# Start of the midpoint phase: edge product moved into the first phase, input rows staged in the hub buffer, y stores split by quad, second list pass ordered behind the first phase

A Trainium2 kernel in Tile, reviewed for correctness before it was run.

## The reference

~~~python
import numpy as np
import jax
import jax.numpy as jnp
def _softmax(x, axis=-1):
    return jax.nn.softmax(x, axis=axis)
def _gelu(x):
    return jax.nn.gelu(x, approximate=True)
def _silu(x):
    return jax.nn.silu(x)
def _sigmoid(x):
    return jax.nn.sigmoid(x)
def _layernorm(x, axis=-1, eps=1e-5):
    m = jnp.mean(x, axis=axis, keepdims=True)
    v = jnp.var(x, axis=axis, keepdims=True)
    return (x - m) / jnp.sqrt(v + eps)
def _scatter_add(tgt, idx, src, axis=0):
    return tgt.at[idx].add(src)
def _segment_sum(src, seg, n):
    return jax.ops.segment_sum(src, seg, n)
kernel_name = 'mk_adj_preln_d2_adj_512_76e627'
def setup_inputs(seed: int = 0):
    np.random.seed(seed)
    _w = jnp.asarray
    def _rec_inputs():
        import jax
        import jax.numpy as jnp
        _gk = jax.random.key(seed)
        x = -2.928e-07 + 0.001 * jax.random.normal(jax.random.fold_in(_gk, 1), (4096, 512), jnp.float32)
        _w = (1.0 + jnp.arange(4096, dtype=jnp.float32)) ** -0.5
        _w = _w / _w.mean()
        _pij = jnp.clip(0.00195312 * _w[:, None] * _w[None, :], 0.0, 1.0)
        _a = jax.random.uniform(jax.random.fold_in(_gk, 2), (4096, 4096)) < _pij
        _a = jnp.logical_or(_a, jnp.eye(4096, dtype=bool))
        _af = _a.astype(jnp.float32)
        _af = _af * jax.random.uniform(jax.random.fold_in(_gk, 3), (4096, 4096), jnp.float32, 0.05, 0.00012207)
        adj = _af
        return x, adj
    x, adj = _rec_inputs()
    def _L0_gnn_setup():
        import jax, jax.numpy as jnp
        import numpy as np
        KAPPA = -1.0
        EPS = 1e-10
        N, D_IN, D_OUT = (8192, 512, 512)
        def _artan_k(x):
            sc = np.sqrt(-KAPPA)
            return jnp.arctanh(jnp.clip(sc * x, -1.0 + 1e-07, 1.0 - 1e-07)) / sc
        def _tan_k(x):
            sc = np.sqrt(-KAPPA)
            return jnp.tanh(sc * x) / sc
        def _clamp_abs(x, eps=EPS):
            return jnp.where(x >= 0, 1.0, -1.0) * jnp.maximum(jnp.abs(x), eps)
        def _norm(x):
            return jnp.sqrt(jnp.maximum(jnp.sum(x * x, axis=-1, keepdims=True), EPS * EPS))
        def mobius_matvec(W, x):
            x_norm = _norm(x)
            mx = x @ W
            mx_norm = _norm(mx)
            res = _tan_k(mx_norm / x_norm * _artan_k(x_norm)) * (mx / mx_norm)
            return jnp.where(mx_norm <= EPS, 0.0, res)
        def mobius_scalar_mul(r, x):
            x_norm = _norm(x)
            return _tan_k(r * _artan_k(x_norm)) * (x / x_norm)
        def weighted_midpoint_lincomb(A, X):
            gamma = jnp.maximum(2.0 / (1.0 + KAPPA * jnp.sum(X * X, axis=-1, keepdims=True)), 1e-15)
            denom = _clamp_abs(A @ (gamma - 1.0))
            nom = A @ (gamma * X)
            two_mean = nom / denom
            sq = jnp.sum(two_mean * two_mean, axis=-1, keepdims=True)
            a_mean = two_mean / (1.0 + jnp.sqrt(jnp.maximum(1.0 + KAPPA * sq, EPS)))
            alpha = jnp.sum(A, axis=-1, keepdims=True)
            return mobius_scalar_mul(alpha, a_mean)
        def logmap0(x):
            xn = _norm(x)
            return _artan_k(xn) * x / xn
        def expmap0(u):
            un = _norm(u)
            return _tan_k(un) * u / un
        key = jax.random.key(seed)
        k1, k2, k3 = jax.random.split(key, 3)
        X = jax.random.normal(k1, (N, D_IN), dtype=jnp.float32) * 0.001
        A_hat = jax.random.uniform(k2, (N, N), dtype=jnp.float32) / N
        W = jax.random.normal(k3, (D_IN, D_OUT), dtype=jnp.float32) * 0.01
        return {'X': X, 'A_hat': A_hat, 'W': W}
    _L0_gnn_all = _L0_gnn_setup()
    _L0_gnn_in = {k: v for k, v in _L0_gnn_all.items() if k in ('W', )}
    del _L0_gnn_all
    def _L1_gnn_setup():
        import jax, jax.numpy as jnp
        import numpy as np
        N = 8192
        D_IN = 512
        D_OUT = 512
        NEG_BIG = -9000000000000000.0
        key = jax.random.key(seed)
        kx, ka, kw, kb, kn, ke = jax.random.split(key, 6)
        x = jax.random.normal(kx, (N, D_IN), dtype=jnp.float32)
        adj = (jax.random.uniform(ka, (N, N)) > 0.9).astype(jnp.float32)
        stdv = 1.0 / np.sqrt(D_OUT)
        weight = jax.random.uniform(kw, (D_IN, D_OUT), minval=-stdv, maxval=stdv, dtype=jnp.float32)
        bias = jax.random.uniform(kb, (D_OUT,), minval=-stdv, maxval=stdv, dtype=jnp.float32)
        node_w = jax.random.uniform(kn, (D_IN, 1), minval=-1.0, maxval=1.0, dtype=jnp.float32)
        stdv_e = 1.0 / np.sqrt(D_IN)
        edge_w = jax.random.uniform(ke, (D_IN, D_IN), minval=-stdv_e, maxval=stdv_e, dtype=jnp.float32)
        return {'x': x, 'adj': adj, 'weight': weight, 'bias': bias, 'node_w': node_w, 'edge_w': edge_w}
    _L1_gnn_all = _L1_gnn_setup()
    _L1_gnn_in = {k: v for k, v in _L1_gnn_all.items() if k in ('weight', 'bias', 'node_w', 'edge_w', )}
    del _L1_gnn_all
    return {
        "x": x,
        "adj": adj,
        "L0_gnn_W": _L0_gnn_in["W"],
        "L1_gnn_weight": _L1_gnn_in["weight"],
        "L1_gnn_bias": _L1_gnn_in["bias"],
        "L1_gnn_node_w": _L1_gnn_in["node_w"],
        "L1_gnn_edge_w": _L1_gnn_in["edge_w"],
    }
def reference(x, adj, L0_gnn_W, L1_gnn_weight, L1_gnn_bias, L1_gnn_node_w, L1_gnn_edge_w):
    import jax
    import jax.numpy as jnp
    def _L0_gnn_ref(X, A_hat, W):
        import jax, jax.numpy as jnp
        import numpy as np
        KAPPA = -1.0
        EPS = 1e-10
        N, D_IN, D_OUT = (8192, 512, 512)
        def _artan_k(x):
            sc = np.sqrt(-KAPPA)
            return jnp.arctanh(jnp.clip(sc * x, -1.0 + 1e-07, 1.0 - 1e-07)) / sc
        def _tan_k(x):
            sc = np.sqrt(-KAPPA)
            return jnp.tanh(sc * x) / sc
        def _clamp_abs(x, eps=EPS):
            return jnp.where(x >= 0, 1.0, -1.0) * jnp.maximum(jnp.abs(x), eps)
        def _norm(x):
            return jnp.sqrt(jnp.maximum(jnp.sum(x * x, axis=-1, keepdims=True), EPS * EPS))
        def mobius_matvec(W, x):
            x_norm = _norm(x)
            mx = x @ W
            mx_norm = _norm(mx)
            res = _tan_k(mx_norm / x_norm * _artan_k(x_norm)) * (mx / mx_norm)
            return jnp.where(mx_norm <= EPS, 0.0, res)
        def mobius_scalar_mul(r, x):
            x_norm = _norm(x)
            return _tan_k(r * _artan_k(x_norm)) * (x / x_norm)
        def weighted_midpoint_lincomb(A, X):
            gamma = jnp.maximum(2.0 / (1.0 + KAPPA * jnp.sum(X * X, axis=-1, keepdims=True)), 1e-15)
            denom = _clamp_abs(A @ (gamma - 1.0))
            nom = A @ (gamma * X)
            two_mean = nom / denom
            sq = jnp.sum(two_mean * two_mean, axis=-1, keepdims=True)
            a_mean = two_mean / (1.0 + jnp.sqrt(jnp.maximum(1.0 + KAPPA * sq, EPS)))
            alpha = jnp.sum(A, axis=-1, keepdims=True)
            return mobius_scalar_mul(alpha, a_mean)
        def logmap0(x):
            xn = _norm(x)
            return _artan_k(xn) * x / xn
        def expmap0(u):
            un = _norm(u)
            return _tan_k(un) * u / un
        XW = mobius_matvec(W, X)
        AXW = weighted_midpoint_lincomb(A_hat, XW)
        return expmap0(jax.nn.relu(logmap0(AXW)))
    def _L1_gnn_ref(x, adj, weight, bias, node_w, edge_w):
        import jax, jax.numpy as jnp
        import numpy as np
        N = 8192
        D_IN = 512
        D_OUT = 512
        NEG_BIG = -9000000000000000.0
        node_att = jax.nn.softmax(x @ node_w, axis=0)
        h = x @ edge_w
        e = h @ h.T
        e = jnp.where(adj > 0, e, NEG_BIG)
        edge_att = jax.nn.softmax(e, axis=1)
        combined_att = node_att * edge_att
        support = x @ weight
        output = adj * combined_att @ support
        return output + bias
    h = jnp.maximum(_layernorm(x, axis=-1), 0.0)
    x = x + _L0_gnn_ref(h, adj, L0_gnn_W)
    h = jnp.maximum(_layernorm(x, axis=-1), 0.0)
    x = x + _L1_gnn_ref(h, adj, L1_gnn_weight, L1_gnn_bias, L1_gnn_node_w, L1_gnn_edge_w)
    return x
~~~

## The kernel before

This version passed the check below.

Parts that the change does not touch are left out, as marked.

~~~python
from itertools import cycle
from contextlib import ExitStack
import concourse.bass as bass
import concourse.tile as tile
from concourse import bass_isa, mybir
from concourse._compat import with_exitstack
from concourse.masks import make_identity
F32 = mybir.dt.float32
BF16 = mybir.dt.bfloat16
U32 = mybir.dt.uint32
I32 = mybir.dt.int32
AF = mybir.ActivationFunctionType
ALU = mybir.AluOpType
AX = mybir.AxisListType
PSUM = bass.MemoryType.PSUM
DRAM = bass.MemoryType.DRAM
P = 128
EPS = 1e-10
CLIP = 1.0 - 1e-7
LN_EPS = 1e-5
NEG_BIG = -9000000000000000.0
SEGMENTS = [0, 16, 8, 8, 7, 6, 6, 5] + [5] * 8 + [4] * 8 + [3] * 8
ROW_SLOTS = [0, 20, 14, 12, 11, 9, 9, 8, 8, 8, 6, 7, 6, 5, 5, 6, 5, 5, 5, 5, 5, 4, 5, 4] + [4] * 8
ROW_SUMS = 2
REST = 16
LIST_CAPS = (64, 24, 24, 24)
Z_MIN, Z_MAX = 1e-20, 1e30
E_MAX = 80.0
TINY = 1e-30
ATANH_CLIP = 8.317766166719343
# ... lines 31 to 33 left out
class RowMath:
    def __init__(self, nc, pool):
        self.nc, self.pool = nc, pool
    def tile(self, tag, T):
        W = T if T < 2 else -(-T // 8) * 8
        return self.pool.tile([P, W], F32, tag=f"{tag}{W}", name=tag)[:, :T]
    def sqrt(self, v, T):
        nc = self.nc
        s = self.tile("sq_s", T)
        nc.scalar.activation(s, v, AF.Sqrt)
        r = self.tile("sq_r", T)
        nc.vector.reciprocal(r, s)
        q = self.tile("sq_q", T)
        nc.vector.scalar_tensor_tensor(q, v, 0.5, r, ALU.mult, ALU.mult)
        o = self.tile("sq_o", T)
        nc.vector.scalar_tensor_tensor(o, s, 0.5, q, ALU.mult, ALU.add)
        return o
    def norm(self, sumsq, T):
        m = self.tile("nm", T)
        self.nc.vector.tensor_scalar(m, sumsq, EPS * EPS, None, ALU.max)
        return self.sqrt(m, T)
    def artanh_clipped(self, n, T):
        nc = self.nc
        z = self.tile("at_z", T)
        nc.vector.tensor_scalar(z, n, CLIP, None, ALU.min)
        d = self.tile("at_d", T)
        nc.vector.tensor_scalar(d, z, -1.0, 1.0, ALU.mult, ALU.add)
        nc.vector.reciprocal(d, d)
        q = self.tile("at_q", T)
        nc.vector.scalar_tensor_tensor(q, z, 1.0, d, ALU.add, ALU.mult)
        ln = self.tile("at_ln", T)
        nc.scalar.activation(ln, q, AF.Ln)
        z2 = self.tile("at_z2", T)
        nc.vector.tensor_mul(z2, z, z)
        p = self.tile("at_p", T)
        nc.vector.tensor_scalar(p, z2, 1.0 / 13.0, None, ALU.mult)
        for k in (11, 9, 7, 5, 3):
            pn = self.tile("at_p", T)
            nc.vector.scalar_tensor_tensor(pn, p, 1.0 / k, z2, ALU.add, ALU.mult)
            p = pn
        o = self.tile("at_o", T)
        nc.vector.scalar_tensor_tensor(o, p, 1.0, z, ALU.add, ALU.mult)
        large = self.tile("at_l", T)
        nc.vector.tensor_scalar(large, z, 0.25, None, ALU.is_ge)
        big = self.tile("at_big", T)
# ... lines 79 to 81 left out
    def tanh(self, v, T):
        o = self.tile("th", T)
        self.nc.scalar.activation(o, v, AF.Tanh)
        return o
    def mul(self, a, b, T, tag="ml"):
        o = self.tile(tag, T)
        self.nc.vector.tensor_mul(o, a, b)
        return o
    def recip(self, a, T, tag="rc"):
        o = self.tile(tag, T)
# ... lines 92 to 106 left out
):
    nc = tc.nc
    N, D = x.shape
    NT = N // P
    DC = D // P
    T4 = 4
    NG = NT // T4
    T2 = 2
    JB = 4
    CB = 512
    NCB = N // CB
    KC = CB // P
    AB = 1024
    LAG = 2
    const = ctx.enter_context(tc.tile_pool(name="const", bufs=1))
    res = ctx.enter_context(tc.tile_pool(name="res", bufs=1))
    wstack = ctx.enter_context(ExitStack())
    wpool = wstack.enter_context(tc.tile_pool(name="wpool", bufs=1, side="right"))
    small = ctx.enter_context(tc.tile_pool(name="small", bufs=4))
    psum = ctx.enter_context(tc.tile_pool(name="psum", bufs=1, space=PSUM))
    dram = ctx.enter_context(tc.tile_pool(name="dram", bufs=1, space=DRAM))
    def bank(tag, bufs):
        return psum.tile([P, CB], F32, tag=tag, name=tag, bufs=bufs)
# ... lines 130 to 133 left out
    def load_weight(tag, w):
        t = wpool.tile([P, DC, D], F32, tag=tag, name=tag)
        nc.sync.dma_start(t, w.rearrange("(c p) f -> p c f", p=P))
        return t
    ident = const.tile([P, P], F32, tag="ident", name="ident")
# ... lines 139 to 141 left out
    for g in range(NG):
        xt = res.tile([P, T4, D], F32, tag=f"x{g}", name=f"x{g}")
        nc.sync.dma_start(xt, x[g * T4 * P : (g + 1) * T4 * P, :].rearrange("(t p) d -> p t d", p=P))
        x_sb.append(xt)
    def layernorm(pool, xs, T, bufs):
        st = small.tile([P, T, nc.vector.BN_STATS_DIM], F32, tag=f"st{T}", name="st")
        mv = small.tile([P, T, nc.vector.BN_AGGR_DIM], F32, tag=f"mv{T}", name="mv")
# ... lines 149 to 154 left out
        z = pool.tile([P, T, D], F32, tag="z", name="z", bufs=bufs)
# ... lines 156 to 160 left out
    def relu_transposed(pool, z, T):
        hT = pool.tile([P, DC, T * P], F32, tag="hT", name="hT", bufs=2)
# ... lines 163 to 169 left out
    with tc.tile_pool(name="ab", bufs=1) as ab:
        Y = [ab.tile([P, T2, D], F32, tag=f"Y{g}", name=f"Y{g}") for g in range(NT // T2)]
        G = [ab.tile([P, T2, 2], F32, tag=f"G{g}", name=f"G{g}") for g in range(NT // T2)]
        for g in range(NT // T2):
# ... lines 174 to 177 left out
            for t in range(T2):
                junk = ab.tile([P, D], F32, tag="junk", name="junk", bufs=2)
# ... lines 180 to 184 left out
            for t in range(T2):
# ... lines 186 to 191 left out
                junk = ab.tile([P, D], F32, tag="junk", name="junk", bufs=2)
# ... lines 193 to 205 left out
            for t in range(T2):
                nc.vector.tensor_scalar(Y[g][:, t, :], Y[g][:, t, :], s[:, t : t + 1], None, ALU.mult)
                junk = ab.tile([P, D], F32, tag="junk", name="junk", bufs=2)
# ... lines 209 to 219 left out
        for g in range(NT // T2):
# ... lines 221 to 223 left out
            for b in range(NT // JB):
                at_sb = ab.tile([P, JB, T2 * P], F32, tag="adjT", name="adjT", bufs=6)
# ... lines 226 to 236 left out
            da = small.tile([P, T2, 2], F32, tag="da", name="da")
# ... lines 238 to 248 left out
            tm = ab.tile([P, T2, D], F32, tag="tm", name="tm", bufs=2)
            sq = row_scalars("sq", T2)
            for t in range(T2):
                nc.scalar.activation(tm[:, t, :], nom[t], AF.Copy, scale=rd[:, t : t + 1])
                junk = ab.tile([P, D], F32, tag="junk", name="junk", bufs=2)
# ... lines 254 to 270 left out
            for t in range(T2):
                nc.scalar.activation(tm[:, t, :], tm[:, t, :], AF.Relu, scale=lc[:, t : t + 1])
                junk = ab.tile([P, D], F32, tag="junk", name="junk", bufs=2)
# ... lines 274 to 283 left out
            xd = dram.tile([P, T2, D], F32, tag=f"x1_{g}", name=f"x1_{g}")
            nc.gpsimd.dma_start(xd, xs)
            x1_dram.append(xd)
    cd = ctx.enter_context(tc.tile_pool(name="cd", bufs=1))
    hhT = [cd.tile([P, DC, T4 * P], F32, tag=f"hhT{g}", name=f"hhT{g}") for g in range(NG)]
    natt = cd.tile([P, NT], F32, tag="natt", name="natt")
    adj_sb = {}
    def load_adj(r):
        adj_sb[r] = []
        for b in range(N // AB):
            a = cd.tile([P, AB], F32, tag="adj", name="adj", bufs=6)
            nc.sync.dma_start(a, adj[r * P : (r + 1) * P, b * AB : (b + 1) * AB])
            adj_sb[r].append(a)
    with tc.tile_pool(name="c", bufs=1) as cp:
        nw = cp.tile([P, D], F32, tag="nw", name="nw")
        nc.sync.dma_start(nw, node_w.rearrange("d one -> (d one)").partition_broadcast(P))
        logit = cp.tile([P, NT], F32, tag="logit", name="logit")
        load_adj(0)
        for g in range(NG):
            z = layernorm(cp, x_sb[g], T4, 1)
            for t in range(T4):
                junk = cp.tile([P, D], F32, tag="junk", name="junk", bufs=2)
# ... lines 306 to 331 left out
        nexp = cp.tile([P, NT], F32, tag="nexp", name="nexp")
# ... lines 333 to 338 left out
    dp = ctx.enter_context(tc.tile_pool(name="d", bufs=1))
    bias_sb = dp.tile([P, D], F32, tag="bias", name="bias")
# ... lines 341 to 345 left out
    def scores(r, k):
        if k == 0:
            e_sb[r] = []
            neg_max[r] = small.tile([P, NCB], F32, tag="cmax", name="cmax")
# ... lines 350 to 358 left out
        mask = dp.tile([P, CB], F32, tag="mask", name="mask", bufs=2)
        nc.vector.tensor_scalar(mask, adj_cols(r, k), 0.0, NEG_BIG, ALU.is_le, ALU.mult)
        e = dp.tile([P, CB], F32, tag="e", name="e", bufs=NCB + LAG + 2)
# ... lines 362 to 364 left out
    def softmax(r):
        nm = row_scalars("rmax", 1)
        nc.vector.tensor_reduce(nm, neg_max.pop(r), AX.X, ALU.max, negate=True)
        zsum[r] = small.tile([P, NCB], F32, tag="zsum", name="zsum")
# ... lines 369 to 372 left out
    def attend(r, k):
        if k == 0:
            acc[r] = bank("sm", 2)
            x1[r] = dp.tile([P, D], F32, tag="x1", name="x1", bufs=2)
# ... lines 377 to 381 left out
        wT = dp.tile([P, CB], F32, tag="wT", name="wT", bufs=3)
# ... lines 383 to 392 left out
    def finish(r):
# ... lines 394 to 396 left out
        o = dp.tile([P, D], F32, tag="o", name="o", bufs=2)
# ... lines 398 to 427 left out
):
    nc = tc.nc
    N, D = x.shape
    NT = N // P
    DC = D // P
    T4 = 4
    T8 = 8
    NK = NT // T8
    CB = 512
    YD = D + 2
    YP = D + 16
    NS = ROW_SLOTS
# ... lines 440 to 442 left out
    NW = N - P
    const = ctx.enter_context(tc.tile_pool(name="const", bufs=1))
    res = ctx.enter_context(tc.tile_pool(name="res", bufs=1))
    small = ctx.enter_context(tc.tile_pool(name="small", bufs=3))
    psum = ctx.enter_context(tc.tile_pool(name="psum", bufs=1, space=PSUM))
    dram = ctx.enter_context(tc.tile_pool(name="dram", bufs=1, space=DRAM))
    all_banks = [psum.tile([P, CB], F32, tag=f"bank{i}", name=f"bank{i}") for i in range(8)]
    dealt = {}
    def deal(**uses):
        for use, which in uses.items():
            dealt[use] = cycle([all_banks[i] for i in which])
    def bank(use):
        return next(dealt[use])
    deal(acc=(0, 1, 2), own=(3, 4), mm=(5,), end=(6, 7))
# ... lines 457 to 459 left out
    def rsqrt(v, T, plus=0.0, low=None):
# ... lines 461 to 465 left out
        half = rm.pool.tile([P, W16], U32, tag="rs_h", name="rs_h")[:, :T]
        nc.vector.tensor_scalar(half, w.bitcast(U32), 1, None, ALU.logical_shift_right)
        guess = rm.pool.tile([P, W16], U32, tag="rs_g", name="rs_g")[:, :T]
# ... lines 469 to 481 left out
    ident = const.tile([P, P], F32, tag="ident", name="ident")
    make_identity(nc, ident)
    ones = const.tile([P, 1], F32, tag="ones", name="ones")
    nc.vector.memset(ones, 1.0)
    rows_of = const.tile([P, P], F32, tag="rows_of", name="rows_of")
    nc.gpsimd.iota(rows_of, [[1, P]], base=0, channel_multiplier=0, allow_small_or_imprecise_dtypes=True)
    ends_of = {n: segment_ends(n, P, N) for n in sorted(set(SEGMENTS)) if n}
    starts = const.tile([P, 8 * sum(ends_of)], F32, tag="starts", name="starts")
# ... lines 490 to 495 left out
    row_col = const.tile([P, 1], F32, tag="row_col", name="row_col")
    nc.gpsimd.iota(row_col, [[0, 1]], base=0, channel_multiplier=1, allow_small_or_imprecise_dtypes=True)
    nc.vector.tensor_scalar(starts, starts, row_col, None, ALU.add)
    past = const.tile([P, 1], F32, tag="past", name="past")
    nc.vector.tensor_scalar(past, row_col, 1.0 / P, float(N), ALU.mult, ALU.add)
    own_key = const.tile([P, NT], F32, tag="own_key", name="own_key")
# ... lines 502 to 508 left out
    share = const.tile([P, K2], F32, tag="share", name="share")
    nc.vector.tensor_reduce(share, ident.rearrange("p (m k) -> p k m", k=K2), AX.X, ALU.add)
    ones4 = const.tile([T4, P], F32, tag="ones4", name="ones4")
    nc.vector.memset(ones4, 1.0)
    of_tile = const.tile([T4, T4, P], F32, tag="of_tile", name="of_tile")
# ... lines 514 to 517 left out
    over = const.tile([P, 4 * NT], F32, tag="over", name="over")
# ... lines 519 to 523 left out
    negative = const.tile([P, 2 * NT], F32, tag="negative", name="negative")
    nc.vector.memset(negative, 0.0)
    diag = const.tile([P, NT], F32, tag="diag", name="diag")
    nc.gpsimd.memset(diag[:, 0:1], 0.0)
    neg_e = const.tile([P, NT], F32, tag="neg_e", name="neg_e")
    y_end = const.tile([P, NT, 2], F32, tag="y_end", name="y_end")
    nc.gpsimd.memset(y_end, 1.0)
    logit = const.tile([P, NT], F32, tag="logit", name="logit")
    natt = const.tile([P, NT], F32, tag="natt", name="natt")
    z_hub = const.tile([P, NT], F32, tag="z_hub", name="z_hub")
    nc.gpsimd.memset(z_hub, 0.0)
    g_off = [sum(NS[:t]) for t in range(NT + 1)]
    NG = g_off[NT]
    idx = const.tile([P, NG], U32, tag="idx", name="idx")
    vals = const.tile([P, NG], F32, tag="vals", name="vals")
    nc.vector.memset(vals, 0.0)
    vpos = const.tile([P, NG], F32, tag="vpos", name="vpos")
    idx_c = const.tile([P, NT], U32, tag="idx_c", name="idx_c")
    vals_c = const.tile([P, NT], F32, tag="vals_c", name="vals_c")
    nc.vector.memset(vals_c, 0.0)
    vpos_c = const.tile([P, NT], F32, tag="vpos_c", name="vpos_c")
    vrec = const.tile([P, NT], F32, tag="vrec", name="vrec")
    row_0 = const.tile([P, NT], F32, tag="row_0", name="row_0")
    nc.gpsimd.iota(row_0, [[P, NT]], base=0, channel_multiplier=0, allow_small_or_imprecise_dtypes=True)
    idx_row = const.tile([P, NT], U32, tag="idx_row", name="idx_row")
    row_f = const.tile([P, NT], F32, tag="row_f", name="row_f")
    idx_v = const.tile([P, NT], U32, tag="idx_v", name="idx_v")
    gam_of = vpos
    alpha_of = const.tile([P, NT], F32, tag="alpha_of", name="alpha_of")
    ends = const.tile([P, NT, 2], F32, tag="ends", name="ends")
    hub = res.tile([P, N], F32, tag="hub", name="hub")
    y0 = res.tile([P, YD], F32, tag="y0", name="y0")
    s0 = res.tile([P, YD], F32, tag="s0", name="s0")
    u0 = res.tile([P, D], F32, tag="u0", name="u0")
    nc.gpsimd.memset(u0, 0.0)
    z0 = res.tile([P, CB], F32, tag="z0", name="z0")
    nc.gpsimd.memset(z0, 0.0)
    gT0 = res.tile([P, DC, P], F32, tag="gT0", name="gT0")
    y_dram = dram.tile([N, YP], F32, tag="y", name="y")
    h_dram = dram.tile([N, D], F32, tag="h", name="h")
    g_dram = dram.tile([N, YP], F32, tag="g", name="g")
    x1_dram = dram.tile([N, D], F32, tag="x1", name="x1")
    def quad_rows(a, q):
        return a[q * T4 * P : (q + 1) * T4 * P, :].rearrange("(t p) d -> p t d", p=P)
    def tile_rows(a, t):
        return a[t * P : (t + 1) * P, :]
    def layernorm_relu(dst, xs):
        T = len(xs)
        st = small.tile([P, T4, nc.vector.BN_STATS_DIM], F32, tag="st", name="st")
        mv = small.tile([P, T4, nc.vector.BN_AGGR_DIM], F32, tag="mv", name="mv")
# ... lines 574 to 579 left out
        for t in range(T):
            nc.scalar.activation(
                dst[:, t, :D], xs[t], AF.Relu, bias=shift[:, t : t + 1], scale=rstd[:, t : t + 1]
            )
    def transposed(hT, z, T):
        for c in range(DC):
            tp = bank("own")
            for t in range(T):
                nc.tensor.transpose(tp[:, t * P : (t + 1) * P], z[:, t, c * P : (c + 1) * P], ident)
            nc.scalar.copy(hT[:, c, : T * P], tp[:, : T * P])
    def chunks_transposed(dst, rows):
        tp = bank("mm")
        for c in range(DC):
            nc.tensor.transpose(tp[:, c * P : (c + 1) * P], rows[:, c * P : (c + 1) * P], ident)
        nc.scalar.copy(dst.rearrange("p c r -> p (c r)"), tp)
    def gather(dst, table, index, last):
        nc.gpsimd.indirect_dma_start(
            out=dst,
            out_offset=None,
# ... lines 599 to 603 left out
    adj_t_vals = adj_t.rearrange("j (i o) -> (j i) o", o=1)
    last_row, last_entry = (nc.gpsimd.to_reg(n - 1) for n in (N, N * N))
    class Ring:
        def __init__(self, rows):
            self.rows, self.next = rows, 0
        def take(self, n):
            if self.next + n > self.rows.shape[1]:
                self.next = 0
            self.next += n
            return self.rows[:, self.next - n : self.next, :]
    s_stack, a_stack = ExitStack(), ExitStack()
    s_pool = s_stack.enter_context(tc.tile_pool(name="s", bufs=1, side="right"))
    a_pool = a_stack.enter_context(tc.tile_pool(name="a", bufs=1))
    ML = T8 * L2
    spread = s_pool.tile([ML, ML, K2], F32, tag="spread", name="spread")
    nc.scalar.copy(
        spread, ident[:ML, :ML].rearrange("p (m o) -> p m o", o=1).to_broadcast([ML, ML, K2])
    )
    CW = 8 * max(max(SEGMENTS[:T8]), T4 * max(SEGMENTS[T8:]))
    VW = 768
    parts_of_row = {n: [P, min(e, key=lambda c: abs(c - (P + N) // 2)), N] for n, e in ends_of.items()}
    AW = max(b - a for c in parts_of_row.values() for a, b in zip(c, c[1:]))
    rest_w = [REST] + [SEGMENTS[b * T8] * 8 for b in range(1, NK)]
    rest_dram = [dram.tile([T8 * P, w], F32, tag=f"rest{b}", name="rest") for b, w in enumerate(rest_w)]
    def scratch(tag, n, bufs=1, dt=F32):
        return s_pool.tile([P, CW], dt, tag=tag, name=tag, bufs=bufs)[:, :n]
    def count_positive(a):
        rows = a.shape[0]
        junk = s_pool.tile([P, CB], F32, tag="junk_l", name="junk", bufs=1)[:rows, : a.shape[1]]
        nc.vector.scalar_tensor_tensor(junk, a, 0.0, a, ALU.is_gt, ALU.bypass, accum_out=count_over()[:rows])
    def scan(t, cv, ci):
        ends = ends_of[SEGMENTS[t]]
        parts = parts_of_row[SEGMENTS[t]]
        s = 0
        for i, (c0, c1) in enumerate(zip(parts, parts[1:])):
            a = s_pool.tile([P, AW], F32, tag="adj", name="adj", bufs=3)[:, : c1 - c0]
            nc.sync.dma_start(a, adj[t * P : (t + 1) * P, c0:c1])
            junk = s_pool.tile([P, AW], BF16, tag="junk_s", name="junk", bufs=1)[:, : c1 - c0]
            nc.scalar.activation(
                junk, a, AF.Relu, scale=-1.0, accum_out=negative[:, 2 * t + i : 2 * t + i + 1]
            )
            c = c0
            while c < c1:
                seg = a[:, c - c0 : ends[s] - c0]
                nc.vector.max(out=cv[:, s, :], in_=seg)
# ... lines 649 to 664 left out
    def scan_unit(tiles):
        t0, T = tiles[0], len(tiles)
        n, K = SEGMENTS[t0], max(NS[t] for t in tiles)
        W = n * 8
# ... lines 669 to 698 left out
        R = -(-K // 8) if far else -(-(K + REST) // 8)
        top = s_pool.tile([P, 48], F32, tag="top", name="top", bufs=2)[:, : T * R * 8]
# ... lines 701 to 735 left out
        if far:
            for t1, m in slot_runs(tiles, W):
                i, j, K = t1 - t0, g_off[t1], NS[t1]
                pairs = s_pool.tile([P, VW], F32, tag="pairs", name="pairs", bufs=1)[:, : m * K * W]
# ... lines 740 to 750 left out
        else:
            for k in range(K):
                j = g_off[t0] + k
                junk = s_pool.tile([P, 8 * max(SEGMENTS)], F32, tag="junk_v", name="junk", bufs=1)[:, :W]
# ... lines 755 to 766 left out
        yield
    def weave(main, n, *others):
        done = [0] * len(others)
        for i, _ in enumerate(main):
# ... lines 771 to 784 left out
    def rest_lists(b):
        W = rest_w[b]
        k1 = s_pool.tile([P, CB], F32, tag="k1", name="k1", bufs=1)[:, : T8 * W]
# ... lines 788 to 793 left out
        lst = s_pool.tile([P, max(LIST_CAPS)], F32, tag="lst", name="lst", bufs=1)[:, :cap]
# ... lines 795 to 799 left out
        key = s_pool.tile([P, CB], F32, tag="key2", name="key2", bufs=1)[:ML, : q * cap]
        nc.scalar.copy(key, ps[:ML, : q * cap])
        lst2 = s_pool.tile([ML, K2], F32, tag="lst2", name="lst2", bufs=1)
        yield from top_rounds(lst2, key, K2)
        ps = bank("mm")
        for t in range(T8):
            nc.tensor.matmul(
                ps[:, t * K2 : (t + 1) * K2],
                spread[:, t * L2 : (t + 1) * L2, :].rearrange("p m k -> p (m k)"),
                lst2,
                start=True,
                stop=True,
                skip_group_check=True,
            )
        sh = s_pool.tile([P, CB], F32, tag="junk_l", name="sh", bufs=1).rearrange("p (g k) -> p g k", k=K2)
# ... lines 815 to 819 left out
        part = lambda tag, dt: s_pool.tile([P, T8], dt, tag=tag, name=tag, bufs=1)
# ... lines 821 to 842 left out
    def lists_of(b):
# ... lines 844 to 847 left out
        def pieces():
            for u in units:
                yield from scan_unit(u)
            yield from rest_lists(b)
        n = 0
        for u in units:
            K, W = NS[u[0]], SEGMENTS[u[0]] * 8
            n += len(u) + 3 + (len(list(slot_runs(u, W))) if b else K // 4)
        return pieces(), n + LIST_CAPS[b] // 8 + K2 // 8 + 4
    def one_hot(pool, t, weight):
        oh = pool.tile([P, P], F32, tag="oh", name="oh", bufs=3)
        nc.vector.tensor_scalar(oh, rows_of, row_f[:, t : t + 1], weight, ALU.is_equal, ALU.mult)
        return oh
    def diagonal(pool, weight):
        d = pool.tile([P, P], F32, tag="dg", name="dg", bufs=5)
        nc.scalar.activation(d, ident, AF.Copy, scale=weight)
        return d
    w0_sb = a_pool.tile([P, DC, D], F32, tag="w0", name="w0")
    nc.sync.dma_start(w0_sb, w0.rearrange("(c p) f -> p c f", p=P))
    def first_tile_block(pool, tiles):
        n = len(tiles)
        a0 = pool.tile([P, T4, P], F32, tag="a0", name="a0", bufs=2)[:, :n, :]
        nc.sync.dma_start(
            a0, adj_t[tiles[0] * P : (tiles[-1] + 1) * P, 0:P].rearrange("(t p) i -> p t i", p=P)
        )
        return a0
    ys, sums_of = {}, {}
    def midpoint_inputs(k):
        y, sums = ys[k], sums_of[k]
        both, rec = norm(sums, 2 * T8)
        xn, mn, mss = both[:, :T8], both[:, T8:], sums[:, T8:]
        at = artanh_clipped(xn, T8)
        arg = mul(mul(mn, rec[:, :T8], T8), at, T8, "arg")
        th = tanh(arg, T8)
        yield
        s = mul(th, rec[:, T8:], T8, "s")
        sl = row_scalars("sl", T8)
        nc.vector.scalar_tensor_tensor(sl, mss, EPS * EPS, s, ALU.is_gt, ALU.mult)
        gam = mul(mul(mss, sl, T8), sl, T8, "Xss")
        nc.vector.tensor_scalar(gam, gam, -1.0, 1.0, ALU.mult, ALU.add)
        nc.vector.reciprocal(gam, gam)
        gm = row_scalars("gm", T8)
        nc.vector.tensor_scalar(gm, gam, 2.0, 1e-15, ALU.mult, ALU.max)
        nc.vector.tensor_scalar(y[:, :, D], gm, -1.0, None, ALU.add)
        nc.vector.tensor_scalar(y_end[:, k * T8 : (k + 1) * T8, 0], gm, -1.0, None, ALU.add)
        sg = mul(sl, gm, T8, "sg")
        for t in range(T8):
            nc.scalar.activation(y[:, t, :D], y[:, t, :D], AF.Copy, scale=sg[:, t : t + 1])
        nc.sync.dma_start(
            y_dram[k * T8 * P : (k + 1) * T8 * P, :].rearrange("(t p) d -> p t d", p=P), y
        )
        if k == 0:
            nc.scalar.copy(y0, y[:, 0, :YD])
        a0 = [first_tile_block(a_pool, range(4 * q, 4 * q + 4)) for q in (2 * k, 2 * k + 1)]
        ps, pe = bank("acc"), bank("end")
        for cols, o in ((slice(0, D), ps), (slice(D, YD), pe[:, :2])):
            for t in range(T8):
# ... lines 905 to 908 left out
        if k == 0:
            nc.scalar.copy(s0[:, :D], ps)
            nc.vector.tensor_copy(ends[:, 0, :], pe[:, :2])
        else:
            nc.vector.tensor_add(s0[:, :D], s0[:, :D], ps)
            nc.vector.tensor_add(ends[:, 0, :], ends[:, 0, :], pe[:, :2])
    def hidden_rows():
        NQ = NT // T4
        xs, chains = {}, []
        def prepare(q):
            xs[q] = a_pool.tile([P, T4, D], F32, tag="x", name="x", bufs=3)
            nc.sync.dma_start(xs[q], quad_rows(x, q))
            layernorm_relu(xs[q], [xs[q][:, t, :] for t in range(T4)])
        prepare(0)
        prepare(1)
        yield
        for q in range(NQ):
            k, i = q // 2, q % 2
            if i == 0:
                ys[k] = a_pool.tile([P, T8, YP], F32, tag="y", name="y", bufs=2)
                nc.gpsimd.memset(ys[k][:, :, D + 1 :], 1.0)
                sums_of[k] = row_scalars("sums", 2 * T8)
            y, sums = ys[k], sums_of[k]
            hT = a_pool.tile([P, DC, T4 * P], F32, tag="hT", name="hT", bufs=1)
            transposed(hT, xs[q], T4)
            for t in range(T4):
                r = i * T4 + t
                junk = a_pool.tile([P, D], F32, tag="junk", name="junk", bufs=1)
                nc.scalar.activation(junk, xs[q][:, t, :], AF.Square, accum_out=sums[:, r : r + 1])
                ps = bank("acc")
                for c in range(DC):
                    nc.tensor.matmul(
                        ps, hT[:, c, t * P : (t + 1) * P], w0_sb[:, c, :], start=(c == 0), stop=(c == DC - 1)
                    )
                nc.scalar.copy(y[:, r, :D], ps)
                junk = a_pool.tile([P, D], F32, tag="junk", name="junk", bufs=1)
                nc.scalar.activation(junk, ps, AF.Square, accum_out=sums[:, T8 + r : T8 + r + 1])
                if t == 1 and q + 2 < NQ:
                    prepare(q + 2)
                for c in chains:
                    next(c, None)
                yield
            if i:
                chains = [midpoint_inputs(k)]
        for _ in range(3):
            next(chains[0], None)
            yield
    weave(hidden_rows(), NT + 4, lists_of(0))
    for i in range(4):
        nc.sync.dma_start(
            hub[:, i * N // 4 : (i + 1) * N // 4], adj_t[0:P, i * N // 4 : (i + 1) * N // 4]
        )
    a_stack.close()
    b_stack = ExitStack()
    deal(acc=(0, 1), own=(2, 3, 4))
    bp = b_stack.enter_context(tc.tile_pool(name="b", bufs=1))
    nw = bp.tile([P, D], F32, tag="nw", name="nw")
    nc.sync.dma_start(nw, node_w.rearrange("d one -> (d one)").partition_broadcast(P))
    rows_y = Ring(bp.tile([P, 12, YP], F32, tag="yg", name="yg"))
    nc.gpsimd.memset(rows_y.rows, 0.0)
    def midpoint_sums(t, dst):
        own = bp.tile([P, D], F32, tag="row", name="yown", bufs=2)
        nc.scalar.dma_start(own, tile_rows(y_dram, t)[:, :D])
        ps, pe = bank("acc"), bank("end")
        wh = hub[:, t * P : (t + 1) * P]
        nc.tensor.matmul(ps, wh, y0[:, :D], start=True, stop=False)
        nc.tensor.matmul(pe[:, :2], wh, y0[:, D:YD], start=True, stop=False)
        for k0 in range(0, NS[t], T4):
            n = min(T4, NS[t] - k0)
            yg, j0 = rows_y.take(n), g_off[t] + k0
            for k in range(n):
                j = j0 + k
                gather(yg[:, k, :], y_dram[:, :], idx[:, j : j + 1], last_row)
                nc.tensor.matmul(ps, diagonal(bp, vals[:, j : j + 1]), yg[:, k, :D], start=False, stop=False)
                yield
            nc.scalar.copy(gam_of[:, j0 : j0 + n], yg[:, :, D])
        yg = rows_y.take(1)[:, 0, :]
        gather(yg, y_dram[:, :], idx_c[:, t : t + 1], last_row)
        oh = one_hot(bp, t, vals_c[:, t : t + 1])
        nc.tensor.matmul(ps, oh, yg[:, :D], start=False, stop=True)
        nc.tensor.matmul(pe[:, :2], oh, yg[:, D:YD], start=False, stop=True)
        d = diag[:, t : t + 1]
        nc.vector.scalar_tensor_tensor(dst, own, d, ps, ALU.mult, ALU.add)
        nc.vector.scalar_tensor_tensor(ends[:, t, :], y_end[:, t, :], d, pe[:, :2], ALU.mult, ALU.add)
        yield
    def midpoint(parts):
        tm = [part[:, i, :] for _, part in parts for i in range(part.shape[1])]
        T = len(tm)
        pair = row_scalars("ends", 2 * T)
# ... lines 998 to 1018 left out
        for t in range(T):
            junk = bp.tile([P, D], F32, tag="junk_a", name="junk", bufs=1)
# ... lines 1021 to 1031 left out
        sq, om = pair[:, :T], pair[:, T:]
        nc.vector.tensor_mul(sq, mul(raw, rd, T), rd)
        nc.vector.tensor_scalar(om, sq, -1.0, 1.0, ALU.mult, ALU.add)
        nc.vector.tensor_scalar(om, om, EPS, None, ALU.max)
# ... lines 1036 to 1041 left out
        nc.vector.tensor_scalar(an, an, EPS, None, ALU.max)
        v = mul(artanh_clipped(an, T), alpha, T, "v")
        nc.vector.tensor_scalar(v, v, ATANH_CLIP, -ATANH_CLIP, ALU.min, ALU.max)
        ls = mul(mul(mul(v, ra, T), recip(an, T), T), rd, T, "ls")
        us = row_scalars("us", T)
        for t in range(T):
            nc.scalar.activation(tm[t][:, :D], tm[t][:, :D], AF.Relu, scale=ls[:, t : t + 1])
            junk = bp.tile([P, D], F32, tag="junk_a", name="junk", bufs=1)
            nc.scalar.activation(junk, tm[t][:, :D], AF.Square, accum_out=us[:, t : t + 1])
        yield
        un, ru = norm(us, T)
        th = tanh(un, T)
        yield
        return mul(th, ru, T, "f")
    m_sb = bp.tile([P, DC, D], F32, tag="m", name="m")
    def edge_product():
        edge_sb = bp.tile([P, T4, D], F32, tag="tm", name="edge", bufs=3)
        nc.sync.dma_start(edge_sb[:, :, :D], edge_w.rearrange("(c p) f -> p c f", p=P))
        edgeT = bp.tile([P, DC, T4 * P], F32, tag="hT", name="edgeT", bufs=1)
        transposed(edgeT, edge_sb, DC)
        yield
        for a in range(DC):
            ps = bank("own")
            for c in range(DC):
                nc.tensor.matmul(
                    ps, edgeT[:, c, a * P : (a + 1) * P], edgeT[:, c, :], start=(c == 0), stop=(c == DC - 1)
                )
            nc.scalar.copy(m_sb[:, a, :], ps)
            yield
    rows_gt = [bp.tile([P, YP], F32, tag=f"gt{i}", name="gt") for i in range(2)]
    for r in rows_gt:
        nc.gpsimd.memset(r, 0.0)
    def attention_inputs(tiles, xs, scale):
        T, t0 = len(tiles), tiles[0]
        rows = slice(t0 * P, (t0 + T) * P)
        x1 = []
        for t in range(T):
            r = t0 + t
            xr = bp.tile([P, D], F32, tag="xr", name="xr", bufs=4)
            nc.scalar.dma_start(xr, tile_rows(x, r))
            nc.vector.scalar_tensor_tensor(xr, xs[:, t, :D], scale[:, t : t + 1], xr, ALU.mult, ALU.add)
            nc.sync.dma_start(tile_rows(x1_dram, r), xr)
            x1.append(xr)
        h = xs
        layernorm_relu(h, x1)
        nc.sync.dma_start(h_dram[rows, :].rearrange("(t p) d -> p t d", p=P), h[:, :, :D])
        yield
        hT = bp.tile([P, DC, T4 * P], F32, tag="hT", name="hT", bufs=1)
        transposed(hT, h, T)
        def edge_rows(t, ps, gt):
            r = t0 + t
            junk = bp.tile([P, D], F32, tag="junk_d", name="junk", bufs=1)
# ... lines 1094 to 1096 left out
            nc.vector.tensor_copy(gt[:, D : D + 1], neg_e[:, r : r + 1])
            nc.sync.dma_start(tile_rows(g_dram, r), gt)
        before = None
        for t in range(T):
            r = t0 + t
            ps = bank("own")
            for c in range(DC):
                nc.tensor.matmul(
# ... lines 1105 to 1110 left out
            junk = bp.tile([P, D], F32, tag="junk_d", name="junk", bufs=1)
# ... lines 1112 to 1127 left out
        p = bp.tile([P, CB], F32, tag="junk", name="p0", bufs=2)
# ... lines 1129 to 1133 left out
        m = bp.tile([P, CB], F32, tag="junk", name="m0", bufs=2)
        nc.vector.scalar_tensor_tensor(m[:, :n], a0, 0.0, tp[:, :n], ALU.is_gt, ALU.mult)
        nc.vector.tensor_add(z0[:, :n], z0[:, :n], m[:, :n])
        w = bp.tile([P, CB], F32, tag="junk", name="w0_", bufs=2)
# ... lines 1138 to 1145 left out
        if t0 == 0:
            return
        nT = bank("mm")
        nc.tensor.transpose(nT[:T, :P], neg_e[:, t0 : t0 + T], ident)
        by_row = bp.tile([P, CB], F32, tag="junk", name="by_row", bufs=2).rearrange("p (t i) -> p t i", i=P)
# ... lines 1151 to 1154 left out
        nc.tensor.matmul(
            ps[:, :n], ones4[:T, :], by_row.rearrange("p t i -> p (t i)"), start=False, stop=True,
            skip_group_check=True,
        )
        p = bp.tile([P, CB], F32, tag="junk", name="ph", bufs=2)
        nc.scalar.activation(p[:, :n], ps[:, :n], AF.Exp)
        yield
        m = bp.tile([P, CB], F32, tag="junk", name="mh", bufs=2)
        hub_rows = hub[:, rows]
        nc.vector.scalar_tensor_tensor(m[:, :n], hub_rows, 0.0, p[:, :n], ALU.is_gt, ALU.mult)
        nc.vector.tensor_mul(hub_rows, m[:, :n], hub_rows)
        zp = bank("own")
        for t in range(T):
            nc.tensor.matmul(
                zp[:, t : t + 1], m[:, t * P : (t + 1) * P], ones, start=True, stop=True, skip_group_check=True
            )
        yield
        nc.vector.tensor_copy(z_hub[:, t0 : t0 + T], zp[:, :T])
    tm0 = s0[:, :D].rearrange("p (t d) -> p t d", t=1)
    def first_tile():
        yield from edge_product()
        f = yield from midpoint([([0], tm0)])
        yield from attention_inputs([0], tm0, f)
    units = [list(range(k * T8, k * T8 + T8)) for k in range(NK - 1)]
    units += [list(range(24, 28)), [28, 29], [30, 31]]
    assert sorted(t for unit in units for t in unit) == list(range(NT))
    parts_of = {}
    def unit_sums(u):
        parts_of[u] = []
        for i in range(0, len(units[u]), T4):
            tiles = [t for t in units[u][i : i + T4] if t]
            tm = bp.tile([P, T4, D], F32, tag="tm", name="tm", bufs=3)[:, : len(tiles), :]
            parts_of[u].append((tiles, tm))
            for i, t in enumerate(tiles):
                yield from midpoint_sums(t, tm[:, i, :])
    def unit_groups(u):
        return sum(NS[t] + 1 for t in units[u])
    def unit_inputs(u):
        yield
        f = yield from midpoint(parts_of[u])
        o = 0
        for tiles, tm in parts_of[u]:
            yield from attention_inputs(tiles, tm, f[:, o : o + len(tiles)])
            o += len(tiles)
    def pieces_of(u):
        return 5 + sum(len(tiles) + 5 for tiles, _ in parts_of[u])
    weave(unit_sums(0), unit_groups(0), (first_tile(), 17), lists_of(1))
    for u in (1, 2):
        weave(unit_sums(u), unit_groups(u), (unit_inputs(u - 1), pieces_of(u - 1)), lists_of(u + 1))
    s_stack.close()
    hp = ctx.enter_context(tc.tile_pool(name="hp", bufs=1, side="right"))
    rows_h = [hp.tile([P, D], F32, tag=f"hg{i}", name="hg") for i in range(16)]
    for r in rows_h:
        nc.scalar.memzero(r)
    weight_sb = hp.tile([P, DC, D], F32, tag="weight", name="weight")
    nc.sync.dma_start(weight_sb, weight.rearrange("(c p) f -> p c f", p=P))
    bias_sb = hp.tile([P, D], F32, tag="bias", name="bias")
    nc.sync.dma_start(bias_sb, bias.partition_broadcast(P))
    rows_own = {k: [hp.tile([P, D], F32, tag=f"{k}{i}", name=k) for i in range(2)] for k in ("x1", "g_own", "h_own")}
    c2 = unit_inputs(2)
    def some_of(it, n):
        for _ in range(n):
            next(it, None)
            yield
    n = pieces_of(2)
    weave(unit_sums(3), unit_groups(3), (some_of(c2, n * 2 // 3), n * 2 // 3))
    weave(unit_sums(4), unit_groups(4), (c2, n - n * 2 // 3))
    weave(unit_sums(5), unit_groups(5), (unit_inputs(3), pieces_of(3)))
    for u in (4, 5):
        for _ in unit_inputs(u):
            pass
    nc.vector.tensor_scalar(vpos, vals, 0.0, None, ALU.max)
    nc.vector.tensor_scalar(vpos_c, vals_c, 0.0, None, ALU.max)
    tiny = bp.tile([P, NT], F32, tag="tiny", name="tiny")
# ... lines 1229 to 1233 left out
    own_w = const.tile([P, NT], F32, tag="own_w", name="own_w")
    nc.vector.tensor_scalar(own_w, diag, 0.0, None, ALU.max)
    deal(acc=(0, 1, 5), mm=(2, 3, 4))
    dealt["own"] = dealt["mm"]
    b_stack.close()
    dp = ctx.enter_context(tc.tile_pool(name="d", bufs=1))
    for k, n in (("x1", 5), ("g_own", 3), ("h_own", 4)):
        rows_own[k] += [dp.tile([P, D], F32, tag=f"{k}{i}", name=k) for i in range(2, n)]
    late = [dp.tile([P, D], F32, tag=f"hg{i}", name="hg") for i in range(30)]
    rows_h += late
    rows_g = [dp.tile([P, YP], F32, tag=f"gg{i}", name="gg") for i in range(3)]
    h0 = s0
    z_all = dp.tile([P, NT], F32, tag="z_all", name="z_all")
# ... lines 1247 to 1251 left out
    AHEAD = 2
    taken, done = 0, 0
    def loads(n):
# ... lines 1255 to 1257 left out
        if t:
            for k, m, table in (("g_own", 3, g_dram), ("h_own", 4, h_dram)):
                own[k] = rows_own[k][n % m]
                nc.sync.dma_start(own[k], tile_rows(table, t)[:, :D])
        nc.sync.dma_start(own["x1"], tile_rows(x1_dram, t))
        if not t:
            return
        own["hg"] = []
        own["gg"] = rows_g[n % len(rows_g)]
        for k in range(NS[t] + 1):
            if k == min(NS[t], 3):
                gather(own["gg"], g_dram[:, :], idx_row[:, t : t + 1], last_row)
            while taken - done >= len(rows_h):
                yield
            own["hg"].append(rows_h[taken % len(rows_h)])
            taken += 1
            i = idx[:, g_off[t] + k : g_off[t] + k + 1] if k < NS[t] else idx_c[:, t : t + 1]
# ... lines 1275 to 1287 left out
    def products(n):
        t, own = seq[n], of[n]
        K = NS[t]
        e = own["e"] = dp.tile([P, max(NS) + 1], F32, tag="e", name="e", bufs=3)[:, : K + 1]
        for k in range(K + 1):
            other = own["g_own"] if k < K else own["gg"][:, :D]
            junk = dp.tile([P, D], F32, tag="junk", name="junk", bufs=1)
# ... lines 1295 to 1299 left out
    def exponentials(n):
# ... lines 1301 to 1305 left out
        u = own["u"] = dp.tile([P, D], F32, tag="u", name="u", bufs=4)
        nc.scalar.activation(u, own["h_own"], AF.Copy, scale=own_w[:, t : t + 1])
    def entries(n):
# ... lines 1309 to 1312 left out
        junk = small.tile([P, max(NS)], F32, tag="junk_e", name="junk")[:, :K]
# ... lines 1314 to 1319 left out
    def sums(n):
        nonlocal done
        t, own = seq[n], of[n]
        K = NS[t]
# ... lines 1324 to 1333 left out
    def first_sums(n):
        zcol = dp.tile([P, P], F32, tag="zc", name="zc", bufs=1)
# ... lines 1336 to 1353 left out
    def transposed_sums(n):
        own = of[n]
        own["uT"] = dp.tile([P, DC, P], F32, tag="uT", name="uT", bufs=3)
# ... lines 1357 to 1439 left out
def adj_preln_kernel(ctx: ExitStack, tc: tile.TileContext, *args: bass.AP):
    nc = tc.nc
    flag = ctx.enter_context(tc.tile_pool(name="flag", bufs=1))
    fails = flag.tile([1, 1], I32, tag="fails", name="fails")
# ... lines 1444 to 1447 left out
_OUT = ((4096, 512), "float32")
def kernel(x, adj, L0_gnn_W, L1_gnn_weight, L1_gnn_bias, L1_gnn_node_w, L1_gnn_edge_w):
# ... lines 1450 to 1465 left out
    for name, a in ins.items():
        a = _np.ascontiguousarray(a)
        arrays[f"in_{name}_dram"] = a
        args.append(nc.dram_tensor(f"in_{name}_dram", a.shape, mybir.dt.from_np(a.dtype), kind="ExternalInput").ap())
    shape, dtype = _OUT
    args.append(nc.dram_tensor("out_dram", shape, mybir.dt.from_np(_np.dtype(dtype)), kind="ExternalOutput").ap())
# ... lines 1472 to 1476 left out
~~~

## The change

The change shortens the hand-over between the first phase (hidden rows and list building) and the midpoint phase. The `edge_w` product is computed at the tail of the first phase: `m_sb` and the gather ring move to a pool that outlives it, and the idle ring serves as the transposed-operand scratch before it is zeroed. Two of the three input staging buffers live in `hub`, which is not loaded until later, and `y` goes to DRAM in half-size stores on the Activation queue as soon as each four tiles are scaled. Priorities and an ordering edge keep the vector work of the second list pass from delaying the last midpoint inputs.

~~~diff
--- before.py
+++ after.py
@@ -1,4 +1,5 @@
+from collections import deque
 from itertools import cycle
 from contextlib import ExitStack
 import concourse.bass as bass
 import concourse.tile as tile
@@ -612,8 +613,12 @@
             self.next += n
             return self.rows[:, self.next - n : self.next, :]
     s_stack, a_stack = ExitStack(), ExitStack()
     s_pool = s_stack.enter_context(tc.tile_pool(name="s", bufs=1, side="right"))
+    m_stack = ExitStack()
+    mp = m_stack.enter_context(tc.tile_pool(name="m", bufs=1))
+    m_sb = mp.tile([P, DC, D], F32, tag="m", name="m")
+    rows_y = Ring(mp.tile([P, 12, YP], F32, tag="yg", name="yg"))
     a_pool = a_stack.enter_context(tc.tile_pool(name="a", bufs=1))
     ML = T8 * L2
     spread = s_pool.tile([ML, ML, K2], F32, tag="spread", name="spread")
     nc.scalar.copy(
@@ -839,8 +844,14 @@
         yield
         for t in range(max(b * T8, 1), b * T8 + T8):
             gather(vals_c[:, t : t + 1], adj_t_vals, idx_v[:, t : t + 1], last_entry)
         yield
+    def behind(ins, it):
+        while True:
+            with tc.issue_after(ins):
+                if next(it, True):
+                    return
+            yield
     def lists_of(b):
         if b:
             units = [list(range(q * T4, q * T4 + T4)) for q in (2 * b + 1, 2 * b)]
         else:
@@ -870,9 +881,9 @@
         nc.sync.dma_start(
             a0, adj_t[tiles[0] * P : (tiles[-1] + 1) * P, 0:P].rearrange("(t p) i -> p t i", p=P)
         )
         return a0
-    ys, sums_of = {}, {}
+    ys, sums_of, last_of_a = {}, {}, []
     def midpoint_inputs(k):
         y, sums = ys[k], sums_of[k]
         both, rec = norm(sums, 2 * T8)
         xn, mn, mss = both[:, :T8], both[:, T8:], sums[:, T8:]
@@ -889,14 +900,15 @@
         gm = row_scalars("gm", T8)
         nc.vector.tensor_scalar(gm, gam, 2.0, 1e-15, ALU.mult, ALU.max)
         nc.vector.tensor_scalar(y[:, :, D], gm, -1.0, None, ALU.add)
         nc.vector.tensor_scalar(y_end[:, k * T8 : (k + 1) * T8, 0], gm, -1.0, None, ALU.add)
-        sg = mul(sl, gm, T8, "sg")
+        sg = row_scalars("sg", T8)
+        last_of_a.append(nc.vector.tensor_mul(sg, sl, gm))
         for t in range(T8):
             nc.scalar.activation(y[:, t, :D], y[:, t, :D], AF.Copy, scale=sg[:, t : t + 1])
-        nc.sync.dma_start(
-            y_dram[k * T8 * P : (k + 1) * T8 * P, :].rearrange("(t p) d -> p t d", p=P), y
-        )
+            if t % T4 == T4 - 1:
+                q = k * T8 // T4 + t // T4
+                nc.scalar.dma_start(quad_rows(y_dram, q), y[:, t + 1 - T4 : t + 1, :])
         if k == 0:
             nc.scalar.copy(y0, y[:, 0, :YD])
         a0 = [first_tile_block(a_pool, range(4 * q, 4 * q + 4)) for q in (2 * k, 2 * k + 1)]
         ps, pe = bank("acc"), bank("end")
@@ -911,16 +923,32 @@
             nc.vector.tensor_copy(ends[:, 0, :], pe[:, :2])
         else:
             nc.vector.tensor_add(s0[:, :D], s0[:, :D], ps)
             nc.vector.tensor_add(ends[:, 0, :], ends[:, 0, :], pe[:, :2])
+    def edge_product(edge_sb):
+        edgeT = rows_y.rows.rearrange("p r d -> p (r d)")[:, : D * DC].rearrange("p (c f) -> p c f", c=DC)
+        transposed(edgeT, edge_sb, DC)
+        yield
+        for a in range(DC):
+            ps = bank("own")
+            for c in range(DC):
+                nc.tensor.matmul(
+                    ps, edgeT[:, c, a * P : (a + 1) * P], edgeT[:, c, :], start=(c == 0), stop=(c == DC - 1)
+                )
+            nc.scalar.copy(m_sb[:, a, :], ps)
+            yield
+        nc.gpsimd.memset(rows_y.rows, 0.0)
     def hidden_rows():
         NQ = NT // T4
         xs, chains = {}, []
+        places = [hub[:, i * T4 * D : (i + 1) * T4 * D].rearrange("p (t d) -> p t d", d=D) for i in range(2)]
+        places.append(a_pool.tile([P, T4, D], F32, tag="x", name="x"))
         def prepare(q):
-            xs[q] = a_pool.tile([P, T4, D], F32, tag="x", name="x", bufs=3)
+            xs[q] = places[q % 3]
             nc.sync.dma_start(xs[q], quad_rows(x, q))
             layernorm_relu(xs[q], [xs[q][:, t, :] for t in range(T4)])
-        prepare(0)
+        with tc.high_priority():
+            prepare(0)
         prepare(1)
         yield
         for q in range(NQ):
             k, i = q // 2, q % 2
@@ -949,10 +977,16 @@
                     next(c, None)
                 yield
             if i:
                 chains = [midpoint_inputs(k)]
-        for _ in range(3):
-            next(chains[0], None)
+            if q == NQ - 2:
+                edge_sb = places[2]
+                nc.sync.dma_start(edge_sb, edge_w.rearrange("(c p) f -> p c f", p=P))
+        edge = edge_product(edge_sb)
+        with tc.high_priority():
+            for _ in chains[0]:
+                pass
+        for _ in edge:
             yield
     weave(hidden_rows(), NT + 4, lists_of(0))
     for i in range(4):
         nc.sync.dma_start(
@@ -963,10 +997,8 @@
     deal(acc=(0, 1), own=(2, 3, 4))
     bp = b_stack.enter_context(tc.tile_pool(name="b", bufs=1))
     nw = bp.tile([P, D], F32, tag="nw", name="nw")
     nc.sync.dma_start(nw, node_w.rearrange("d one -> (d one)").partition_broadcast(P))
-    rows_y = Ring(bp.tile([P, 12, YP], F32, tag="yg", name="yg"))
-    nc.gpsimd.memset(rows_y.rows, 0.0)
     def midpoint_sums(t, dst):
         own = bp.tile([P, D], F32, tag="row", name="yown", bufs=2)
         nc.scalar.dma_start(own, tile_rows(y_dram, t)[:, :D])
         ps, pe = bank("acc"), bank("end")
@@ -1052,23 +1084,8 @@
         un, ru = norm(us, T)
         th = tanh(un, T)
         yield
         return mul(th, ru, T, "f")
-    m_sb = bp.tile([P, DC, D], F32, tag="m", name="m")
-    def edge_product():
-        edge_sb = bp.tile([P, T4, D], F32, tag="tm", name="edge", bufs=3)
-        nc.sync.dma_start(edge_sb[:, :, :D], edge_w.rearrange("(c p) f -> p c f", p=P))
-        edgeT = bp.tile([P, DC, T4 * P], F32, tag="hT", name="edgeT", bufs=1)
-        transposed(edgeT, edge_sb, DC)
-        yield
-        for a in range(DC):
-            ps = bank("own")
-            for c in range(DC):
-                nc.tensor.matmul(
-                    ps, edgeT[:, c, a * P : (a + 1) * P], edgeT[:, c, :], start=(c == 0), stop=(c == DC - 1)
-                )
-            nc.scalar.copy(m_sb[:, a, :], ps)
-            yield
     rows_gt = [bp.tile([P, YP], F32, tag=f"gt{i}", name="gt") for i in range(2)]
     for r in rows_gt:
         nc.gpsimd.memset(r, 0.0)
     def attention_inputs(tiles, xs, scale):
@@ -1171,9 +1188,8 @@
         yield
         nc.vector.tensor_copy(z_hub[:, t0 : t0 + T], zp[:, :T])
     tm0 = s0[:, :D].rearrange("p (t d) -> p t d", t=1)
     def first_tile():
-        yield from edge_product()
         f = yield from midpoint([([0], tm0)])
         yield from attention_inputs([0], tm0, f)
     units = [list(range(k * T8, k * T8 + T8)) for k in range(NK - 1)]
     units += [list(range(24, 28)), [28, 29], [30, 31]]
@@ -1197,9 +1213,10 @@
             yield from attention_inputs(tiles, tm, f[:, o : o + len(tiles)])
             o += len(tiles)
     def pieces_of(u):
         return 5 + sum(len(tiles) + 5 for tiles, _ in parts_of[u])
-    weave(unit_sums(0), unit_groups(0), (first_tile(), 17), lists_of(1))
+    lists, n = lists_of(1)
+    weave(unit_sums(0), unit_groups(0), (first_tile(), 12), (behind(last_of_a[-1].ins, lists), n))
     for u in (1, 2):
         weave(unit_sums(u), unit_groups(u), (unit_inputs(u - 1), pieces_of(u - 1)), lists_of(u + 1))
     s_stack.close()
     hp = ctx.enter_context(tc.tile_pool(name="hp", bufs=1, side="right"))
@@ -1235,8 +1252,9 @@
     nc.vector.tensor_scalar(own_w, diag, 0.0, None, ALU.max)
     deal(acc=(0, 1, 5), mm=(2, 3, 4))
     dealt["own"] = dealt["mm"]
     b_stack.close()
+    m_stack.close()
     dp = ctx.enter_context(tc.tile_pool(name="d", bufs=1))
     for k, n in (("x1", 5), ("g_own", 3), ("h_own", 4)):
         rows_own[k] += [dp.tile([P, D], F32, tag=f"{k}{i}", name=k) for i in range(2, n)]
     late = [dp.tile([P, D], F32, tag=f"hg{i}", name="hg") for i in range(30)]
~~~

## The check

The check is the build for the chip, then a run in the instruction-level simulator with its race detector on. The run must end, and the outputs must be finite and agree with the reference within bounds. The ways it can end:

A. it passes
B. a data race: two accesses to the same memory (SBUF, PSUM or DRAM) that nothing orders, a PSUM bank conflict among them
C. a semaphore race: a wait that different increments can meet, or an increment or clear that is not ordered with a wait and can change what the wait sees
D. deadlock or hang: instructions wait on each other for ever, whether the build finds the cycle, the simulator stops, or the run times out
E. NaN or inf turns up in an output or on the way
F. wrong values: finite, but they differ from the reference by more than the check allows
G. a read of memory that was never written or still holds another tile's data, or an access out of bounds
H. the build refuses the kernel: no space, an operand or instruction that the hardware rules do not allow, or a check of the builder such as low-precision accumulation
I. the chip stops the program with an error

## The review, before the run

**Staging in `hub` (most reuse).** `places` holds two `hub` slices of T4*D = 2048 columns. Together they fill N = 4096 exactly and do not overlap.
- `xs[q] = places[q % 3]`, and `prepare(q + 2)` runs at t == 1 of q. It overwrites `places[(q - 1) % 3]`, whose readers (transposes and Square) were all emitted in trip q-1.
- The tiles are now rewritten instead of rotated. Order therefore rests on tracked write-after-read over the views, which Tile does.
- The later `hub` loads from `adj_t` come after the whole weave and cover all four quarters. Nothing visible reads `hub` as adjacency before that.

**`edge_sb = places[2]`.** The load is emitted at the end of q = 6. There `xs[6]` is place 0 and `xs[7]` is place 1. Place 2 last held q = 5, whose readers are all emitted. `prepare(8)` never happens, so nothing overwrites it. The tile is in `a_pool`, and the product is exhausted before `a_stack.close()`.

**`edgeT` in the ring.** 12*528 = 6336 columns against the 2048 needed. The view is contiguous, and all of it is written by `transposed` before the matmuls read it. `nc.gpsimd.memset(rows_y.rows, 0.0)` follows the last yield. `for _ in edge: yield` runs to StopIteration because `weave` enumerates `main` to its end. Every ring row is therefore zero before the first gather, as before, and a skipped index cannot expose unwritten bytes.

**PSUM.** The product now draws `own` from banks 3 and 4 instead of 2, 3 and 4. Each group opens with `start=(c == 0)` over a full bank and is copied out before reuse under tracked dependencies. Two groups are not interleaved in one bank.

**`y_dram` stores.** q = 2k + t // 4, at t = 3 and t = 7. `y[:, t + 1 - T4 : t + 1, :]` is [128, 4, 528] and matches `quad_rows`. Columns D and D+1 onward are written earlier by the vector op and the memset. Later ACT scaling touches only the other quad. The Trainium skill's page "DMA: Bandwidth & Descriptors" says a shared queue does not order dependent DMAs. The order against gathers and own-row loads comes from Tile's tracking of `y_dram`, as with the previous stores.

**`behind`.** The visible yields are bare, so `next(it, True)` is falsy until exhaustion. The yield sits outside the `with`, so the edge does not leak to other work. `last_of_a[-1]` is the k = 3 `tensor_mul`, emitted before any instruction of `lists_of(1)`. The NoSync edges point backward in program order and make no cycle.

**Priorities and slots.** `prepare(0)` and the last chain move earlier, but first writes within a tag keep code order and data dependencies still hold. The chain is drained in full, so the y stores and `s0` sums for k = 3 are emitted.

**Counts.** `hidden_rows` now yields 1 + 32 + 5 = 38 times against n = 36. That number only paces the weave: `unit_groups(0)` already differs from its true count because tile 0 is skipped. `first_tile` drops from 17 to 12, matching the five yields that left.

**Space.** Per partition:
- New `m` pool: 8192 + 25344 = 33536 B.
- `a_pool`: w0 8192, a0 4096, y 33792, hT 8192, junk 2048, x 8192, giving 64512 B.
- Phase A left side: 98048 B.
- `m` plus the visible `bp` tags: 33536 + about 63.7 kB, plus whatever the hidden lines add, probably about 4 kB for the hub blocks.

The midpoint phase already lives beside the same `s_pool` at about this size, so there is no clear overflow. Pools close in stack order: a, then b, then m.

**Numerics.** Same operations on the same operands.

The least trusted place is the scheduling pair `tc.issue_after` / `tc.high_priority`, because its effect on slot order is not visible in the code. After it comes the fit of phase A.

A 86%, B 3%, C 1%, D 3%, E 1%, F 2%, G 1%, H 3%, I 0%.

Forecast: A

## The result

The version passed the check. It also gave the right result on a Trainium2 chip.

## Which parts matter

Each of these was run through the same check:

- the change without its part at lines 967 to 1070 (from `rows_y = Ring(bp.tile([P, 12, YP], F32, tag="yg", name="yg"))`) of the kernel before: was refused by the build ("ValueError: Not enough space for pool "b" with 99 kb per partition, max_allocated=0 in MemoryType.SB. There was 71.5 kb per partition left /   Pool allocated at kernel.py:998 /   line 1508, in kernel: adj_preln_kernel(tc, *args)")

## Why

**Space is the one point that the run with a part left out decides.** The change opens pool `m` before `a_pool` with `m_sb = mp.tile([P, DC, D], F32, tag="m", name="m")` and `rows_y = Ring(mp.tile([P, 12, YP], F32, tag="yg", name="yg"))`. These take 4*512*4 = 8192 and 12*528*4 = 25344 bytes per partition, 32.75 KiB together.

The run that left both in `bp` as well was refused: `Not enough space for pool "b" with 99 kb per partition`, with `71.5 kb per partition left`. Taking kb as 1024 bytes, removing the duplicates brings `b` down to about 66.25 of 71.5. The old `edge` and `edgeT` tiles used tags `tm` and `hT`, which other code allocates at the same sizes, so deleting them saves nothing. The pair could stand in one of the two pools, but not in both.

**The first phase must fit beside `m` too.** `a_pool` opens beside the same pools, so about 71.5 kb is left for it. Its visible tiles come to 64512 bytes, 63 KiB. With the old `x` ring of three buffers they would be 79 KiB, which does not fit by this count (not run). Staging two of the three buffers in `hub` therefore makes room for `m`, by arithmetic rather than by a run.

**Staging in `hub`.** `xs[q] = places[q % 3]`, and `prepare(q + 2)` at t == 1 writes the place that q-1 used. All readers of q-1 are emitted by then, so tracked write-after-read is enough. A modulus of two would reload the current q before its Square at t = 2 and t = 3, and `sums` would take another quad's rows (not run). The adjacency loads into `hub` come after the weave.

**`edge_sb = places[2]`.** It is loaded at the end of q = 6. Place 0 then belongs to q = 6 and place 1 to q = 7, which is still to be read. Place 2 belonged to q = 5 and is finished. Place 1 would have destroyed the inputs of q = 7 (not run).

**The ring as scratch.** `edgeT` covers 2048 of 6336 columns. `nc.gpsimd.memset(rows_y.rows, 0.0)` stands after the last yield, and `for _ in edge:` runs to the end, so it is emitted before any gather into the ring. Without it, 4288 columns would have no write before the gathers (not run).

**The y stores.** q = 2k + t // 4 selects rows that match `y[:, t + 1 - T4 : t + 1, :]`. Tile's tracking of `y_dram` orders them against later reads; the shared Activation queue does not.

**Ordering edges.** `last_of_a[-1]` belongs to k = 3, since the last chain is drained inside `hidden_rows`. It precedes everything from `lists_of(1)`, so the edges point backward. `behind` yields outside its `with`, so the edge does not spread to the other woven work.

**Not settled.** Only one part was left out in a run. The need for the priorities, `behind`, the store split and the memset was not tested, nor was any effect on time.

## On a chip

The race detector reported nothing between the moved `y_dram` stores and the later `nc.scalar.dma_start(own, tile_rows(y_dram, t)[:, :D])` loads, but nothing shown says whether it counts a shared queue as order. On a chip the order has to come from the waits that Tile emits for `y_dram`: the Trainium skill's "DMA: Bandwidth & Descriptors" says that a shared queue gives no such order and only the completion semaphore does. The recorded chip run gave the right result; nothing shown says how many times it was run.

## The review in hindsight

The forecast of A was right. Much of the risk closed with the trip count over `places[q % 3]` and the finding that place 2 was free at q = 6.

The space estimate held up well. "about 63.7 kB" plus "probably about 4 kB" is close to the 66.25 KiB that the refusal implies for pool `b` once the ring and `m_sb` are subtracted.

The review summed phase A to 98048 B and compared it with the midpoint phase, which already fitted at about that size; that comparison was sound, though the limit in bytes was not known. It ranked the scheduling pair above fit as least trusted. The only failing run was over fit, but that run held the ring and `m_sb` twice, so it does not show the ranking to be wrong. One gap: it did not say that moving two `x` buffers into `hub` is what lets `m` stand beside `a_pool`. Adding the two buffers' 16384 bytes to its own sum gives 114432 B, well above its estimate of about 101 kB for the midpoint phase; that this exceeds the limit follows only from the figures in the refusal.

## What to carry to other kernels

When tiles move to a pool that lives longer, add up every phase that the pool now spans: here the ring and `m_sb` fit in `b` or in `m`, but the build refused them in both. When staging moves into a buffer that is idle until later, count which trip last used each place before giving it a new load. When a DMA store changes queue, look for a tracked dependency or a completion wait, since sharing a queue does not make a write land before a later DMA reads it.
